# Earlier first loads and a Pool-assisted first weight group in the sorted two-stage GEMM kernel

A Trainium2 kernel in raw Bass, reviewed for correctness before it was run.

## The reference

~~~python
import numpy as np
import jax
import jax.numpy as jnp
def _softmax(x, axis=-1):
    return jax.nn.softmax(x, axis=axis)
def _gelu(x):
    return jax.nn.gelu(x, approximate=True)
def _silu(x):
    return jax.nn.silu(x)
def _sigmoid(x):
    return jax.nn.sigmoid(x)
def _layernorm(x, axis=-1, eps=1e-05):
    m = jnp.mean(x, axis=axis, keepdims=True)
    v = jnp.var(x, axis=axis, keepdims=True)
    return (x - m) / jnp.sqrt(v + eps)
def _scatter_add(tgt, idx, src, axis=0):
    return tgt.at[idx].add(src)
def _segment_sum(src, seg, n):
    return jax.ops.segment_sum(src, seg, n)
kernel_name = 'mk_cond_resid_d2_seqx_r2_6278c0'
def setup_inputs(seed: int=0):
    np.random.seed(seed)
    _w = jnp.asarray
    def _rec_inputs():
        import jax
        import jax.numpy as jnp
        _rk = jax.random.key(seed)
        x = -7.109e-05 + 0.9999 * jax.random.normal(jax.random.fold_in(_rk, 1), (32, 128, 2048), jnp.float32)
        _lenS = 128 - jax.random.randint(jax.random.fold_in(_rk, 7), (32,), 0, max(1, 128 // 4) + 1, jnp.int32)
        _lenS2 = 128 - jax.random.randint(jax.random.fold_in(_rk, 8), (32,), 0, max(1, 128 // 4) + 1, jnp.int32)
        itok_B_0_15 = jax.random.randint(jax.random.fold_in(_rk, 11), (32,), 0, 16, jnp.int32)
        itok_B_3_7 = jax.random.randint(jax.random.fold_in(_rk, 12), (32,), 3, 8, jnp.int32)
        return (x, itok_B_0_15, itok_B_3_7)
    x, itok_B_0_15, itok_B_3_7 = _rec_inputs()
    def _L0_cond_setup():
        import jax, jax.numpy as jnp
        import numpy as np
        B, C, T = (64, 128, 2048)
        S, D = (16, 128)
        key = jax.random.key(seed)
        k1, k2, k3 = jax.random.split(key, 3)
        x = jax.random.normal(k1, (B, C, T), dtype=jnp.float32)
        condition = jax.random.randint(k2, (B,), 0, S, dtype=jnp.int64)
        bound = float(np.sqrt(6.0 / C))
        weights = jax.random.uniform(k3, (S, C, D), dtype=jnp.float32, minval=-bound, maxval=bound)
        return {'x': x, 'condition': condition, 'weights': weights}
    _L0_cond_all = _L0_cond_setup()
    _L0_cond_in = {k: v for k, v in _L0_cond_all.items() if k in ('weights',)}
    del _L0_cond_all
    def _L1_cond_setup():
        import jax, jax.numpy as jnp
        import numpy as np
        MAX_LORAS, OUT, IN = (8, 2048, 2048)
        B, S = (4, 1024)
        key = jax.random.key(seed)
        k1, k2, k3 = jax.random.split(key, 3)
        x = jax.random.normal(k1, (B, S, IN), dtype=jnp.float32)
        weight = jax.random.normal(k2, (MAX_LORAS, OUT, IN), dtype=jnp.float32) * 0.02
        adapter_ids = jax.random.randint(k3, (B,), 0, MAX_LORAS, dtype=jnp.int32)
        return {'x': x, 'weight': weight, 'adapter_ids': adapter_ids}
    _L1_cond_all = _L1_cond_setup()
    _L1_cond_in = {k: v for k, v in _L1_cond_all.items() if k in ('weight',)}
    del _L1_cond_all
    return {'x': x, 'itok_B_0_15': itok_B_0_15, 'itok_B_3_7': itok_B_3_7, 'L0_cond_weights': _L0_cond_in['weights'], 'L1_cond_weight': _L1_cond_in['weight']}
def reference(x, itok_B_0_15, itok_B_3_7, L0_cond_weights, L1_cond_weight):
    import jax
    import jax.numpy as jnp
    def _L0_cond_ref(x, condition, weights):
        import jax, jax.numpy as jnp
        import numpy as np
        B, C, T = (64, 128, 2048)
        S, D = (16, 128)
        W = weights[condition]
        return jnp.einsum('bct,bcd->bdt', x, W)
    def _L1_cond_ref(x, weight, adapter_ids):
        import jax, jax.numpy as jnp
        import numpy as np
        MAX_LORAS, OUT, IN = (8, 2048, 2048)
        B, S = (4, 1024)
        w = weight[adapter_ids]
        return jnp.einsum('bsi,boi->bso', x, w)
    x = x + _L0_cond_ref(x, itok_B_0_15, L0_cond_weights)
    x = x + _L1_cond_ref(x, L1_cond_weight, itok_B_3_7)
    return x
_drawn_inputs = setup_inputs
def setup_inputs(seed=0):
    import zlib
    import numpy as np
    out = dict(_drawn_inputs(seed))
    spreads = {}
    factors = {}
    for name, (base, spread) in spreads.items():
        noise = np.random.default_rng([zlib.crc32(name.encode()), seed]).standard_normal(out[name].shape)
        drawn = base * np.exp(spread * noise) if base else spread * noise
        out[name] = jnp.asarray(drawn.astype(out[name].dtype))
    for name, factor in factors.items():
        out[name] = (out[name] * factor).astype(out[name].dtype)
    return out
~~~

## The kernel before

This version passed the check below.

~~~python
from contextlib import ExitStack
import concourse.bass as bass
from concourse import mybir
F32 = mybir.dt.float32
F32R = mybir.dt.float32r
I32 = mybir.dt.int32
ALU = mybir.AluOpType
COPY = mybir.ActivationFunctionType.Copy
AX_X = mybir.AxisListType.X
ds = bass.ds
P = 128
B = 32
T = 2048
NC = 512
CHUNKS = T // NC
STEPS = CHUNKS * B
KB = T // P
SQ = 32
QUAD = P // SQ
PIECES = 4
KP = KB // PIECES
PF = SQ * KP
XF = T // QUAD
OA = NC // SQ
WBUF = KB * NC
HALF = KP * NC // 2
MAXQ = 32
DMA = 16
def build(nc, x, cond, adapter, w0, w1, out):
    ctx = ExitStack()
    with ctx:
        def sb(name, shape, dt=F32):
            return ctx.enter_context(nc.sbuf_tensor(name, shape, dt))
        def ps(name, shape):
            return ctx.enter_context(nc.psum_tensor(name, shape, F32))
        def sem(name):
            return ctx.enter_context(nc.semaphore(name))
        w_high = sb("w_high", [P, 2 * WBUF], F32R)
        w_low = sb("w_low", [P, 2 * WBUF], F32R)
        w_nat = [sb(f"w_nat{s}", [P, OA * PF]) for s in range(2)]
        w_turn = sb("w_turn", [P, KP * NC])
        x_nat = sb("x_nat", [P, QUAD * XF])
        x_turn = sb("x_turn", [P, KB * P])
        x_high = [sb(f"x_high{s}", [P, KB * P], F32R) for s in range(2)]
        x_low = [sb(f"x_low{s}", [P, KB * P], F32R) for s in range(2)]
        z_raw = sb("z_raw", [P, NC])
        z_high = sb("z_high", [P, NC], F32R)
        z_low = sb("z_low", [P, NC], F32R)
        a_full = sb("a_full", [P, P])
        a_high = sb("a_high", [P, P], F32R)
        a_low = sb("a_low", [P, P], F32R)
        out_sb = [sb(f"out_sb{s}", [P, NC]) for s in range(2)]
        ident = sb("ident", [P, P])
        chunk_seq, counting, key_row, not_before, at_step, own, before, before_group, hot = (
            x_turn[:, i * P:(i + 1) * P] for i in range(9))
        by_group = hot[:, 0:2 * MAXQ]
        part_i = sb("part_i", [P, 1], I32)
        seq_i = sb("seq_i", [P, 1], I32)
        quad_i = sb("quad_i", [P, 1], I32)
        ids_row = sb("ids_row", [P, B], I32)
        cond_i = sb("cond_i", [P, 1], I32)
        cols = sb("cols", [P, 15])
        COLS = ["seq", "cond", "result", "group", "first_row", "first_eye", "one",
                "quad", "key", "group_key", "rank", "start", "first", "row", "next_group"]
        def col(first, last=None):
            return cols[:, COLS.index(first):COLS.index(last or first) + 1]
        SEQ, COND, RESULT, GROUP = range(4)
        step_tab = sb("step_tab", [4, STEPS + 2], I32)
        buffer_tab = sb("buffer_tab", [4, STEPS + 2], I32)
        ROW, EYE, FIRST = range(3)
        group_tab = sb("group_tab", [3, 2 * MAXQ + 2], I32)
        z_ps = [ps(f"z_ps{s}", [P, NC]) for s in range(2)]
        out_ps = ps("out_ps", [P, NC])
        group_ps, group_tab_ps, step_ps = z_ps[1][:, 0:1], z_ps[1][0:3, P:P + 2 * MAXQ], z_ps[0][0:4, 0:STEPS]
        ids_loaded = sem("ids_loaded")
        consts_made = sem("consts_made")
        sort_step = sem("sort_step")
        sort_mm = sem("sort_mm")
        group_tables = sem("group_tables")
        step_tables = sem("step_tables")
        w_loaded = [sem(f"w_loaded{s}") for s in range(2)]
        w_diag = sem("w_diag")
        w_half_turned = sem("w_half_turned")
        w_turned = sem("w_turned")
        w_rounded = sem("w_rounded")
        w_ready = sem("w_ready")
        x_loaded = sem("x_loaded")
        x_turned = sem("x_turned")
        x_high_made = sem("x_high_made")
        x_split = sem("x_split")
        a_loaded = sem("a_loaded")
        a_ready = sem("a_ready")
        a_high_made = sem("a_high_made")
        a_split = sem("a_split")
        gemm_done = sem("gemm_done")
        z_copied = sem("z_copied")
        z_split = sem("z_split")
        out_made = sem("out_made")
        out_copied = sem("out_copied")
        out_stored = [sem(f"out_stored{s}") for s in range(2)]
        block = ctx.enter_context(nc.Block())
        def by_step(eng, row, t, most, tab=step_tab):
            return eng.value_load(tab[row:row + 1, ds(t, 1)], min_val=0, max_val=most)
        def of_group(eng, row, q, most):
            return eng.value_load(group_tab[row:row + 1, ds(q, 1)], min_val=0, max_val=most)
        def count_groups(eng):
            return by_step(eng, GROUP, STEPS - 1, MAXQ - 1) + 1
        @block.sync
        def _(sp):
            sp.dma_start(ids_row[:], adapter.partition_broadcast(P)).then_inc(ids_loaded, DMA)
            sp.dma_start(cond_i[:], bass.AP(cond.tensor, 0, [[0, CHUNKS], [1, B], [1, 1]])).then_inc(ids_loaded, DMA)
            sp.wait_ge(group_tables, 1)
            rows = w1.rearrange("e o i -> (e o) i")
            def load_group(q):
                row = of_group(sp, ROW, q, rows.shape[0] - NC)
                chunk = rows[ds(row, NC), :].rearrange("(a p) i -> p a i", p=SQ)
                for m in range(PIECES):
                    s = m % 2
                    sp.wait_ge(w_turned, q * PIECES + m + 1)
                    for b in range(QUAD):
                        i0 = b * (T // QUAD) + m * PF
                        sp.dma_start(w_nat[s][b * SQ:(b + 1) * SQ, :].rearrange("p (a f) -> p a f", f=PF),
                                     chunk[:, :, i0:i0 + PF]).then_inc(w_loaded[s], DMA)
            load_group(0)
            sp.wait_ge(step_tables, 1)
            with sp.Fori(1, count_groups(sp)) as q:
                load_group(q)
        @block.gpsimd
        def _(pool):
            nc.gpsimd.memset(ident[:], 0.0).then_inc(consts_made, 1)
            nc.gpsimd.iota(chunk_seq.rearrange("p (c b) -> p c b", b=B), [[256, CHUNKS], [1, B]], channel_multiplier=0,
                           allow_small_or_imprecise_dtypes=True).then_inc(consts_made, 1)
            nc.gpsimd.iota(counting, [[1, P]], channel_multiplier=0,
                           allow_small_or_imprecise_dtypes=True).then_inc(consts_made, 1)
            nc.gpsimd.iota(part_i[:], [[0, 1]], channel_multiplier=1).then_inc(consts_made, 1)
            pool.wait_ge(consts_made, 1)
            nc.gpsimd.affine_select(out=ident[:], in_=ident[:], compare_op=ALU.not_equal, fill=1.0, base=0,
                                    pattern=[[-1, P]], channel_multiplier=1).then_inc(consts_made, 1)
            pool.wait_ge(consts_made, 5)
            def x_rest(t, s):
                pool.wait_ge(x_high_made, t + 1)
                nc.gpsimd.tensor_tensor(x_low[s][:], x_turn[:], x_high[s][:], ALU.subtract).then_inc(x_split, 1)
            def z_rest(t):
                pool.wait_ge(z_copied, 2 * t + 2)
                nc.gpsimd.tensor_tensor(z_low[:], z_raw[:], z_high[:], ALU.subtract).then_inc(z_split, 1)
            def a_parts(t):
                pool.wait_ge(a_loaded, (t + 1) * DMA)
                nc.gpsimd.tensor_tensor(a_full[:], a_full[:], ident[:], ALU.add).then_inc(a_ready, 1)
                pool.wait_ge(a_high_made, t + 1)
                nc.gpsimd.tensor_tensor(a_low[:], a_full[:], a_high[:], ALU.subtract).then_inc(a_split, 1)
            x_rest(0, 0)
            x_rest(1, 1)
            a_parts(0)
            with pool.Fori(0, STEPS // 2 - 1) as p:
                for s in (1, 0):
                    t = 2 * p + (2 - s)
                    z_rest(t - 1)
                    x_rest(t + 1, 1 - s)
                    a_parts(t)
            z_rest(STEPS - 2)
            a_parts(STEPS - 1)
            z_rest(STEPS - 1)
        @block.scalar
        def _(act):
            act.sem_inc(out_copied, 1)
            def load_x(t):
                b = by_step(act, SEQ, t, B - 1)
                for j in range(QUAD):
                    act.dma_start(x_nat[j * SQ:(j + 1) * SQ, :].rearrange("p (a f) -> p a f", a=QUAD),
                                  x[ds(b, 1), :, j * XF:(j + 1) * XF].rearrange("o (a p) f -> p (o a) f", p=SQ))\
                        .then_inc(x_loaded, DMA)
            def load_a(t):
                c = by_step(act, COND, t, w0.shape[0] - 1)
                act.dma_start(a_full[:], w0[ds(c, 1), :, :].rearrange("o c d -> (o c) d")).then_inc(a_loaded, DMA)
            def take_x(t, s):
                act.wait_ge(x_turned, t + 1)
                nc.scalar.activation(x_high[s][:], x_turn[:], COPY).then_inc(x_high_made, 1)
            def take_z(t, s):
                act.wait_ge(gemm_done, t + 2)
                nc.scalar.activation(z_raw[:], z_ps[s][:], COPY).then_inc(z_copied, 1)
                nc.scalar.activation(z_high[:], z_ps[s][:], COPY).then_inc(z_copied, 1)
            def take_out(t, s, stored):
                at = by_step(act, RESULT, t, B * P * T - NC)
                if stored is not None:
                    act.wait_ge(out_stored[s], stored * DMA)
                act.wait_ge(out_made, t + 1)
                nc.scalar.activation(out_sb[s][:], out_ps[:], COPY).then_inc(out_copied, 1)
                act.wait_ge(out_copied, t + 2)
                act.dma_start(bass.AP(out.tensor, at, [[T, P], [1, NC]]), out_sb[s][:]).then_inc(out_stored[s], DMA)
            def take_a(t):
                act.wait_ge(a_ready, t + 1)
                nc.scalar.activation(a_high[:], a_full[:], COPY).then_inc(a_high_made, 1)
            def beside(t, s, stored, more=True):
                take_z(t - 1, 1 - s)
                if more:
                    take_x(t + 1, 1 - s)
                    load_x(t + 2)
                act.wait_ge(a_split, t)
                load_a(t)
                take_out(t - 1, 1 - s, stored)
                take_a(t)
            act.wait_ge(consts_made, 5)
            nc.scalar.activation(out_sb[0][:, 0:1], ident[:, 0:1], COPY)
            act.wait_ge(step_tables, 1)
            load_x(0)
            load_a(0)
            take_x(0, 0)
            load_x(1)
            for m in range(PIECES):
                for h in range(2):
                    if h == 0:
                        act.wait_ge(w_half_turned, m + 1)
                    else:
                        act.wait_ge(w_turned, m + 3)
                    at = m * KP * NC + h * HALF
                    nc.scalar.activation(w_high[:, at:at + HALF], w_turn[:, h * HALF:(h + 1) * HALF], COPY)\
                        .then_inc(w_rounded, 1)
            take_x(1, 1)
            load_x(2)
            take_a(0)
            beside(1, 1, None)
            beside(2, 0, None)
            with act.Fori(1, STEPS // 2 - 1) as p:
                beside(2 * p + 1, 1, p)
                beside(2 * p + 2, 0, p)
            beside(STEPS - 1, 1, STEPS // 2 - 1, more=False)
            take_z(STEPS - 1, 1)
            take_out(STEPS - 1, 1, STEPS // 2 - 1)
            for s in range(2):
                act.wait_ge(out_stored[s], STEPS // 2 * DMA)
        @block.vector
        def _(dve):
            done = [0]
            def link(instruction):
                done[0] += 1
                instruction.then_inc(sort_step, 1)
                dve.wait_ge(sort_step, done[0])
            dve.sem_inc(w_turned, 2)
            nc.vector.memset(cols[:], 0.0).then_inc(sort_step, 1)
            nc.vector.memset(step_tab[:], 0).then_inc(sort_step, 1)
            done[0] = 2
            dve.wait_ge(consts_made, 5)
            nc.vector.tensor_scalar(seq_i[:], part_i[:], B - 1, None, ALU.bitwise_and).then_inc(sort_step, 1)
            nc.vector.tensor_scalar(quad_i[:], part_i[:], P - B, None, ALU.bitwise_and).then_inc(sort_step, 1)
            done[0] += 2
            dve.wait_ge(sort_step, done[0])
            nc.vector.tensor_copy(col("seq"), seq_i[:]).then_inc(sort_step, 1)
            nc.vector.tensor_copy(col("quad"), quad_i[:]).then_inc(sort_step, 1)
            nc.vector.tensor_scalar(col("result"), quad_i[:], float(NC // B), None, ALU.mult).then_inc(sort_step, 1)
            nc.vector.memset(col("one"), 1.0).then_inc(sort_step, 1)
            done[0] += 4
            dve.wait_ge(sort_step, done[0])
            link(nc.vector.scalar_tensor_tensor(out=col("result"), in0=col("seq"), scalar=float(P * T),
                                                in1=col("result"), op0=ALU.mult, op1=ALU.add))
            dve.wait_ge(ids_loaded, 2 * DMA)
            link(nc.vector.scalar_tensor_tensor(
                out=key_row.rearrange("p (c b) -> p c b", b=B),
                in0=ids_row[:].unsqueeze(1).to_broadcast([P, CHUNKS, B]), scalar=float(B),
                in1=chunk_seq.rearrange("p (c b) -> p c b", b=B), op0=ALU.mult, op1=ALU.add))
            link(nc.vector.tensor_tensor(own, key_row, ident[:], ALU.mult))
            link(nc.vector.reduce_sum(col("key"), own, AX_X))
            nc.vector.tensor_scalar(before, key_row, col("key"), None, ALU.is_lt).then_inc(sort_step, 1)
            nc.vector.tensor_tensor(col("group_key"), col("key"), col("seq"), ALU.subtract).then_inc(sort_step, 1)
            nc.vector.tensor_scalar(not_before, key_row, col("key"), None, ALU.is_ge).then_inc(sort_step, 1)
            done[0] += 3
            dve.wait_ge(sort_step, done[0])
            nc.vector.tensor_scalar(before_group, key_row, col("group_key"), None, ALU.is_lt).then_inc(sort_step, 1)
            nc.vector.reduce_sum(col("rank"), before, AX_X).then_inc(sort_step, 1)
            done[0] += 2
            dve.wait_ge(sort_step, done[0])
            link(nc.vector.reduce_sum(col("start"), before_group, AX_X))
            link(nc.vector.tensor_tensor(col("first"), col("rank"), col("start"), ALU.is_equal))
            assert done[0] == RANKED
            nc.vector.tensor_scalar(at_step, counting, col("rank"), None, ALU.is_equal).then_inc(sort_step, 1)
            nc.vector.tensor_copy(col("cond"), cond_i[:]).then_inc(sort_step, 1)
            nc.vector.tensor_scalar(col("row"), col("quad"), -float(T // B * 256 // B - NC // B), None,
                                    ALU.mult).then_inc(sort_step, 1)
            nc.vector.tensor_tensor(col("first_eye"), col("quad"), col("first"), ALU.mult).then_inc(sort_step, 1)
            done[0] += 4
            dve.wait_ge(sort_step, done[0])
            link(nc.vector.scalar_tensor_tensor(out=col("row"), in0=col("group_key"), scalar=float(T // B),
                                                in1=col("row"), op0=ALU.mult, op1=ALU.add))
            nc.vector.tensor_tensor(col("first_row"), col("row"), col("first"), ALU.mult).then_inc(sort_step, 1)
            dve.wait_ge(sort_mm, 1)
            nc.vector.tensor_scalar(col("group"), group_ps, -1.0, None, ALU.add).then_inc(sort_step, 1)
            nc.vector.tensor_copy(col("next_group"), group_ps).then_inc(sort_step, 1)
            done[0] += 3
            dve.wait_ge(sort_step, done[0])
            nc.vector.tensor_scalar(by_group[:, 0:MAXQ], counting[:, 0:MAXQ], col("group"), None,
                                    ALU.is_equal).then_inc(sort_step, 1)
            nc.vector.tensor_scalar(by_group[:, MAXQ:], counting[:, 0:MAXQ], col("next_group"), None,
                                    ALU.is_ge).then_inc(sort_step, 1)
            done[0] += 2
            assert done[0] == GROUPED
            dve.wait_ge(sort_mm, 2)
            nc.vector.tensor_copy(group_tab[:, 0:2 * MAXQ], group_tab_ps).then_inc(group_tables, 1)
            dve.wait_ge(sort_mm, 3)
            link(nc.vector.tensor_copy(step_tab[:, 0:STEPS], step_ps))
            nc.vector.tensor_scalar(buffer_tab[:], step_tab[:], 1, WBUF.bit_length() - 1, ALU.bitwise_and,
                                    ALU.logical_shift_left).then_inc(step_tables, 1)
            def add_identity(n, m, eye):
                squares = bass.AP(w_nat[m % 2], m * KP * PF, [[OA * PF, P], [PF + SQ, KP], [1, SQ]])
                one = ident[:, ds(eye, SQ)].unsqueeze(1).to_broadcast([P, KP, SQ])
                nc.vector.tensor_tensor(squares, squares, one, ALU.add).then_inc(w_diag, 1)
                dve.wait_ge(w_diag, n + 1)
            def turn(m, r0, r1):
                nat = w_nat[m % 2][:].rearrange("p (a r c) -> p r a c", r=KP, c=SQ)
                turned = w_turn[:].rearrange("p (r a c) -> p r a c", r=KP, c=SQ)
                return nc.vector.transpose(turned[:, r0:r1], nat[:, r0:r1])
            def turn_x(t):
                dve.wait_ge(x_loaded, t * (QUAD * DMA) + QUAD * DMA)
                if not (isinstance(t, int) and t == 0):
                    dve.wait_ge(x_split, t)
                nc.vector.transpose(x_turn[:].rearrange("p (k a c) -> p k a c", a=QUAD, c=SQ),
                                    x_nat[:].rearrange("p (a k c) -> p k a c", a=QUAD, c=SQ))\
                    .then_inc(x_turned, 1)
            eye = of_group(dve, EYE, 0, P - SQ)
            turn_x(0)
            for m in range(PIECES):
                dve.wait_ge(w_loaded[m % 2], (m // 2 + 1) * (QUAD * DMA))
                add_identity(m, m, eye)
                turn(m, 0, KP // 2).then_inc(w_half_turned, 1)
                turn(m, KP // 2, KP).then_inc(w_turned, 1)
                for h in range(2):
                    at = m * KP * NC + h * HALF
                    dve.wait_ge(w_rounded, 2 * m + h + 1)
                    last = nc.vector.tensor_tensor(w_low[:, at:at + HALF], w_turn[:, h * HALF:(h + 1) * HALF],
                                                   w_high[:, at:at + HALF], ALU.subtract)
                last.then_inc(w_ready, 1)
                dve.wait_ge(w_ready, m + 1)
            turn_x(1)
            def prepare(q, buf, eye, m):
                n = q * PIECES + m
                at = buf * WBUF + m * KP * NC
                high = w_high[:, at:at + KP * NC]
                low = w_low[:, at:at + KP * NC]
                dve.wait_ge(w_loaded[m % 2], (q * 2 + m // 2 + 1) * (QUAD * DMA))
                add_identity(n, m, eye)
                dve.wait_ge(w_ready, n)
                turn(m, 0, KP).then_inc(w_turned, 1)
                dve.wait_ge(w_turned, n + 3)
                nc.vector.tensor_copy(high, w_turn[:]).then_inc(w_rounded, 1)
                dve.wait_ge(w_rounded, n + PIECES + 1)
                nc.vector.tensor_tensor(low, w_turn[:], high, ALU.subtract).then_inc(w_ready, 1)
            def turn_ahead(start, end):
                with dve.If(end > start):
                    with dve.Fori(start, end) as t:
                        turn_x(t + 2)
            def beside(q, buf, first=False):
                eye = of_group(dve, EYE, q + 1, P - SQ)
                start = of_group(dve, FIRST, q + MAXQ, STEPS - 1)
                end = of_group(dve, FIRST, q + (MAXQ + 1), STEPS - 1)
                if not first:
                    dve.wait_ge(gemm_done, start + 1)
                for m in range(PIECES):
                    prepare(q + 1, buf, eye, m)
                    if m == 0:
                        turn_x(start + 2)
                    elif m < PIECES - 1:
                        with dve.If(end > start + m):
                            turn_x(start + (m + 2))
                    else:
                        turn_ahead(start + m, end)
            beside(0, 1, first=True)
            with dve.Fori(1, count_groups(dve) - 1, 2) as q:
                beside(q, 0)
                beside(q + 1, 1)
            last_start = of_group(dve, FIRST, count_groups(dve) + (MAXQ - 1), STEPS - 1)
            turn_ahead(last_start, STEPS - 1)
        @block.tensor
        def _(pe):
            pe.sem_inc(gemm_done, 1)
            pe.wait_ge(sort_step, RANKED)
            nc.tensor.matmul(group_ps, not_before, col("first"), start=True, stop=True).then_inc(sort_mm, 1)
            pe.wait_ge(sort_step, GROUPED)
            nc.tensor.matmul(group_tab_ps, col("first_row", "one"), by_group, start=True, stop=True).then_inc(sort_mm, 1)
            nc.tensor.matmul(step_ps, col("seq", "group"), at_step, start=True, stop=True).then_inc(sort_mm, 1)
            pe.wait_ge(step_tables, 1)
            def high_passes(t, s):
                q = by_step(pe, GROUP, t, MAXQ - 1)
                at = by_step(pe, GROUP, t, WBUF, buffer_tab)
                pe.wait_ge(x_high_made, t + 1)
                for k in range(KB):
                    if k % KP == 0:
                        pe.wait_ge(w_ready, q * PIECES + (k // KP + 1))
                    xs = x_high[s][:, k * P:(k + 1) * P]
                    nc.tensor.matmul(z_ps[s][:], xs, w_high[:, ds(at + k * NC, NC)], start=(k == 0), stop=False)
                    nc.tensor.matmul(z_ps[s][:], xs, w_low[:, ds(at + k * NC, NC)], start=False, stop=False)
                return at
            def low_pass(t, s, at):
                pe.wait_ge(x_split, t + 1)
                for k in range(KB):
                    xs = x_low[s][:, k * P:(k + 1) * P]
                    last = nc.tensor.matmul(z_ps[s][:], xs, w_high[:, ds(at + k * NC, NC)],
                                            start=False, stop=(k == KB - 1))
                last.then_inc(gemm_done, 1)
            def by_a(t):
                pe.wait_ge(z_split, t + 1)
                pe.wait_ge(a_split, t + 1)
                pe.wait_ge(out_copied, t + 1)
                nc.tensor.matmul(out_ps[:], a_high[:], z_high[:], start=True, stop=False)
                nc.tensor.matmul(out_ps[:], a_high[:], z_low[:], start=False, stop=False)
                nc.tensor.matmul(out_ps[:], a_low[:], z_high[:], start=False, stop=True).then_inc(out_made, 1)
            def step(t, s):
                at = high_passes(t, s)
                by_a(t - 1)
                low_pass(t, s, at)
            low_pass(0, 0, high_passes(0, 0))
            with nc.Fori(0, STEPS // 2 - 1, engines=(mybir.EngineType.PE,), hint_back_edge=True) as p:
                step(2 * p + 1, 1)
                step(2 * p + 2, 0)
            step(STEPS - 1, 1)
            by_a(STEPS - 1)
RANKED = 19
GROUPED = 29
_INS = ["x", "itok_B_0_15", "itok_B_3_7", "L0_cond_weights", "L1_cond_weight"]
def kernel(**inputs):
    import numpy as np
    import concourse.bacc as bacc
    from concourse.bass_utils import run_bass_kernel_spmd
    nc = bacc.Bacc("TRN2", target_bir_lowering=False, num_devices=1, dynamic_dma_scratch_size=1024)
    arrays, args = {}, []
    for name in _INS:
        a = np.ascontiguousarray(inputs[name])
        arrays[f"in_{name}"] = a
        args.append(nc.dram_tensor(f"in_{name}", a.shape, mybir.dt.from_np(a.dtype), kind="ExternalInput").ap())
    args.append(nc.dram_tensor("out", (B, P, T), F32, kind="ExternalOutput").ap())
    build(nc, *args)
    r = run_bass_kernel_spmd(nc, [arrays], core_ids=[0])
    return r.results[0]["out"]
~~~

## The change

The change shortens the lead-in before the first GEMM. It derives the first sequence and the first weight row directly from the smallest sort key, so the first `x` and `w1` loads start before the full group and step tables exist. GpSimd takes over the second-half `w_low` subtraction for pieces 1 to 3 of group 0, sharing that work with VectorE. PE's step 0 is rewritten with static offsets and runs high, low and remainder passes per block, so it follows the pieces as they arrive.

~~~diff
--- before.py
+++ after.py
@@ -68,23 +68,26 @@
         step_tab = sb("step_tab", [4, STEPS + 2], I32)
         buffer_tab = sb("buffer_tab", [4, STEPS + 2], I32)
         ROW, EYE, FIRST = range(3)
         group_tab = sb("group_tab", [3, 2 * MAXQ + 2], I32)
+        first_key = sb("first_key", [1, 1], I32)
+        first_tab = sb("first_tab", [1, 2], I32)
         z_ps = [ps(f"z_ps{s}", [P, NC]) for s in range(2)]
         out_ps = ps("out_ps", [P, NC])
         group_ps, group_tab_ps, step_ps = z_ps[1][:, 0:1], z_ps[1][0:3, P:P + 2 * MAXQ], z_ps[0][0:4, 0:STEPS]
         ids_loaded = sem("ids_loaded")
         consts_made = sem("consts_made")
         sort_step = sem("sort_step")
         sort_mm = sem("sort_mm")
-        group_tables = sem("group_tables")
-        step_tables = sem("step_tables")
+        first_known = sem("first_known")
+        tables_made = sem("tables_made")
         w_loaded = [sem(f"w_loaded{s}") for s in range(2)]
         w_diag = sem("w_diag")
         w_half_turned = sem("w_half_turned")
         w_turned = sem("w_turned")
         w_rounded = sem("w_rounded")
         w_ready = sem("w_ready")
+        w_helped = sem("w_helped")
         x_loaded = sem("x_loaded")
         x_turned = sem("x_turned")
         x_high_made = sem("x_high_made")
         x_split = sem("x_split")
@@ -108,24 +111,23 @@
         @block.sync
         def _(sp):
             sp.dma_start(ids_row[:], adapter.partition_broadcast(P)).then_inc(ids_loaded, DMA)
             sp.dma_start(cond_i[:], bass.AP(cond.tensor, 0, [[0, CHUNKS], [1, B], [1, 1]])).then_inc(ids_loaded, DMA)
-            sp.wait_ge(group_tables, 1)
+            sp.wait_ge(first_known, 2)
             rows = w1.rearrange("e o i -> (e o) i")
-            def load_group(q):
-                row = of_group(sp, ROW, q, rows.shape[0] - NC)
+            def load_group(q, row):
                 chunk = rows[ds(row, NC), :].rearrange("(a p) i -> p a i", p=SQ)
                 for m in range(PIECES):
                     s = m % 2
                     sp.wait_ge(w_turned, q * PIECES + m + 1)
                     for b in range(QUAD):
                         i0 = b * (T // QUAD) + m * PF
                         sp.dma_start(w_nat[s][b * SQ:(b + 1) * SQ, :].rearrange("p (a f) -> p a f", f=PF),
                                      chunk[:, :, i0:i0 + PF]).then_inc(w_loaded[s], DMA)
-            load_group(0)
-            sp.wait_ge(step_tables, 1)
+            load_group(0, sp.value_load(first_tab[:, 1:2], min_val=0, max_val=rows.shape[0] - NC))
+            sp.wait_ge(tables_made, 2)
             with sp.Fori(1, count_groups(sp)) as q:
-                load_group(q)
+                load_group(q, of_group(sp, ROW, q, rows.shape[0] - NC))
         @block.gpsimd
         def _(pool):
             nc.gpsimd.memset(ident[:], 0.0).then_inc(consts_made, 1)
             nc.gpsimd.iota(chunk_seq.rearrange("p (c b) -> p c b", b=B), [[256, CHUNKS], [1, B]], channel_multiplier=0,
@@ -148,8 +150,13 @@
                 nc.gpsimd.tensor_tensor(a_full[:], a_full[:], ident[:], ALU.add).then_inc(a_ready, 1)
                 pool.wait_ge(a_high_made, t + 1)
                 nc.gpsimd.tensor_tensor(a_low[:], a_full[:], a_high[:], ALU.subtract).then_inc(a_split, 1)
             x_rest(0, 0)
+            for m in range(1, PIECES):
+                at = m * KP * NC + HALF
+                pool.wait_ge(w_rounded, 2 * m + 2)
+                nc.gpsimd.tensor_tensor(w_low[:, at:at + HALF], w_turn[:, HALF:2 * HALF], w_high[:, at:at + HALF],
+                                        ALU.subtract).then_inc(w_helped, 1)
             x_rest(1, 1)
             a_parts(0)
             with pool.Fori(0, STEPS // 2 - 1) as p:
                 for s in (1, 0):
@@ -162,10 +169,11 @@
             z_rest(STEPS - 1)
         @block.scalar
         def _(act):
             act.sem_inc(out_copied, 1)
-            def load_x(t):
-                b = by_step(act, SEQ, t, B - 1)
+            def load_x(t, b=None):
+                if b is None:
+                    b = by_step(act, SEQ, t, B - 1)
                 for j in range(QUAD):
                     act.dma_start(x_nat[j * SQ:(j + 1) * SQ, :].rearrange("p (a f) -> p a f", a=QUAD),
                                   x[ds(b, 1), :, j * XF:(j + 1) * XF].rearrange("o (a p) f -> p (o a) f", p=SQ))\
                         .then_inc(x_loaded, DMA)
@@ -200,10 +208,11 @@
                 take_out(t - 1, 1 - s, stored)
                 take_a(t)
             act.wait_ge(consts_made, 5)
             nc.scalar.activation(out_sb[0][:, 0:1], ident[:, 0:1], COPY)
-            act.wait_ge(step_tables, 1)
-            load_x(0)
+            act.wait_ge(first_known, 2)
+            load_x(0, act.value_load(first_tab[:, 0:1], min_val=0, max_val=B - 1))
+            act.wait_ge(tables_made, 2)
             load_a(0)
             take_x(0, 0)
             load_x(1)
             for m in range(PIECES):
@@ -256,8 +265,13 @@
             link(nc.vector.scalar_tensor_tensor(
                 out=key_row.rearrange("p (c b) -> p c b", b=B),
                 in0=ids_row[:].unsqueeze(1).to_broadcast([P, CHUNKS, B]), scalar=float(B),
                 in1=chunk_seq.rearrange("p (c b) -> p c b", b=B), op0=ALU.mult, op1=ALU.add))
+            link(nc.vector.tensor_reduce(first_key[:], key_row[0:1, 0:B], AX_X, ALU.min))
+            nc.vector.tensor_scalar(first_tab[:, 0:1], first_key[:], B - 1, None, ALU.bitwise_and)\
+                .then_inc(first_known, 1)
+            nc.vector.tensor_scalar(first_tab[:, 1:2], first_key[:], 256 - B, (T // B).bit_length() - 1, ALU.bitwise_and,
+                                    ALU.logical_shift_left).then_inc(first_known, 1)
             link(nc.vector.tensor_tensor(own, key_row, ident[:], ALU.mult))
             link(nc.vector.reduce_sum(col("key"), own, AX_X))
             nc.vector.tensor_scalar(before, key_row, col("key"), None, ALU.is_lt).then_inc(sort_step, 1)
             nc.vector.tensor_tensor(col("group_key"), col("key"), col("seq"), ALU.subtract).then_inc(sort_step, 1)
@@ -292,13 +306,13 @@
                                     ALU.is_ge).then_inc(sort_step, 1)
             done[0] += 2
             assert done[0] == GROUPED
             dve.wait_ge(sort_mm, 2)
-            nc.vector.tensor_copy(group_tab[:, 0:2 * MAXQ], group_tab_ps).then_inc(group_tables, 1)
+            nc.vector.tensor_copy(group_tab[:, 0:2 * MAXQ], group_tab_ps).then_inc(tables_made, 1)
             dve.wait_ge(sort_mm, 3)
             link(nc.vector.tensor_copy(step_tab[:, 0:STEPS], step_ps))
             nc.vector.tensor_scalar(buffer_tab[:], step_tab[:], 1, WBUF.bit_length() - 1, ALU.bitwise_and,
-                                    ALU.logical_shift_left).then_inc(step_tables, 1)
+                                    ALU.logical_shift_left).then_inc(tables_made, 1)
             def add_identity(n, m, eye):
                 squares = bass.AP(w_nat[m % 2], m * KP * PF, [[OA * PF, P], [PF + SQ, KP], [1, SQ]])
                 one = ident[:, ds(eye, SQ)].unsqueeze(1).to_broadcast([P, KP, SQ])
                 nc.vector.tensor_tensor(squares, squares, one, ALU.add).then_inc(w_diag, 1)
@@ -313,23 +327,25 @@
                     dve.wait_ge(x_split, t)
                 nc.vector.transpose(x_turn[:].rearrange("p (k a c) -> p k a c", a=QUAD, c=SQ),
                                     x_nat[:].rearrange("p (a k c) -> p k a c", a=QUAD, c=SQ))\
                     .then_inc(x_turned, 1)
-            eye = of_group(dve, EYE, 0, P - SQ)
             turn_x(0)
             for m in range(PIECES):
                 dve.wait_ge(w_loaded[m % 2], (m // 2 + 1) * (QUAD * DMA))
-                add_identity(m, m, eye)
+                if m >= 2:
+                    dve.wait_ge(w_helped, m - 1)
+                add_identity(m, m, 0)
                 turn(m, 0, KP // 2).then_inc(w_half_turned, 1)
                 turn(m, KP // 2, KP).then_inc(w_turned, 1)
-                for h in range(2):
+                for h in range(2 if m == 0 else 1):
                     at = m * KP * NC + h * HALF
                     dve.wait_ge(w_rounded, 2 * m + h + 1)
                     last = nc.vector.tensor_tensor(w_low[:, at:at + HALF], w_turn[:, h * HALF:(h + 1) * HALF],
                                                    w_high[:, at:at + HALF], ALU.subtract)
                 last.then_inc(w_ready, 1)
                 dve.wait_ge(w_ready, m + 1)
             turn_x(1)
+            dve.wait_ge(w_helped, PIECES - 1)
             def prepare(q, buf, eye, m):
                 n = q * PIECES + m
                 at = buf * WBUF + m * KP * NC
                 high = w_high[:, at:at + KP * NC]
@@ -374,9 +390,9 @@
             nc.tensor.matmul(group_ps, not_before, col("first"), start=True, stop=True).then_inc(sort_mm, 1)
             pe.wait_ge(sort_step, GROUPED)
             nc.tensor.matmul(group_tab_ps, col("first_row", "one"), by_group, start=True, stop=True).then_inc(sort_mm, 1)
             nc.tensor.matmul(step_ps, col("seq", "group"), at_step, start=True, stop=True).then_inc(sort_mm, 1)
-            pe.wait_ge(step_tables, 1)
+            pe.wait_ge(tables_made, 2)
             def high_passes(t, s):
                 q = by_step(pe, GROUP, t, MAXQ - 1)
                 at = by_step(pe, GROUP, t, WBUF, buffer_tab)
                 pe.wait_ge(x_high_made, t + 1)
@@ -404,16 +420,29 @@
             def step(t, s):
                 at = high_passes(t, s)
                 by_a(t - 1)
                 low_pass(t, s, at)
-            low_pass(0, 0, high_passes(0, 0))
+            pe.wait_ge(x_high_made, 1)
+            pe.wait_ge(x_split, 1)
+            for k in range(KB):
+                if k % KP == 0:
+                    pe.wait_ge(w_ready, k // KP + 1)
+                    if k > 0:
+                        pe.wait_ge(w_helped, k // KP)
+                xs = x_high[0][:, k * P:(k + 1) * P]
+                w_block = slice(k * NC, (k + 1) * NC)
+                nc.tensor.matmul(z_ps[0][:], xs, w_high[:, w_block], start=(k == 0), stop=False)
+                nc.tensor.matmul(z_ps[0][:], xs, w_low[:, w_block], start=False, stop=False)
+                last = nc.tensor.matmul(z_ps[0][:], x_low[0][:, k * P:(k + 1) * P], w_high[:, w_block],
+                                        start=False, stop=(k == KB - 1))
+            last.then_inc(gemm_done, 1)
             with nc.Fori(0, STEPS // 2 - 1, engines=(mybir.EngineType.PE,), hint_back_edge=True) as p:
                 step(2 * p + 1, 1)
                 step(2 * p + 2, 0)
             step(STEPS - 1, 1)
             by_a(STEPS - 1)
-RANKED = 19
-GROUPED = 29
+RANKED = 20
+GROUPED = 30
 _INS = ["x", "itok_B_0_15", "itok_B_3_7", "L0_cond_weights", "L1_cond_weight"]
 def kernel(**inputs):
     import numpy as np
     import concourse.bacc as bacc
~~~

## The check

The check is the build for the chip, then a run in the instruction-level simulator with its race detector on. The run must end, and the outputs must be finite and agree with the reference within bounds. The ways it can end:

A. it passes
B. a data race: two accesses to the same memory (SBUF, PSUM or DRAM) that nothing orders, a PSUM bank conflict among them
C. a semaphore race: a wait that different increments can meet, or an increment or clear that is not ordered with a wait and can change what the wait sees
D. deadlock or hang: instructions wait on each other for ever, whether the build finds the cycle, the simulator stops, or the run times out
E. NaN or inf turns up in an output or on the way
F. wrong values: finite, but they differ from the reference by more than the check allows
G. a read of memory that was never written or still holds another tile's data, or an access out of bounds
H. the build refuses the kernel: no space, an operand or instruction that the hardware rules do not allow, or a check of the builder such as low-precision accumulation
I. the chip stops the program with an error

## The review, before the run

**`w_turn` reuse (highest risk).** For pieces 1 to 3, Pool now reads `w_turn[:, HALF:2 * HALF]`, and DVE overwrites it with the next `turn`.
- Pool waits `w_rounded >= 2 * m + 2`. ACT reaches that value only after rounding both halves of piece m.
- DVE waits `w_helped, m - 1` before pieces 2 and 3, that is 1 and 2. These cover Pool's pieces 1 and 2 and, through Pool's own wait, ACT's second-half read.
- Piece 1 needs no such wait, because DVE itself waited `w_rounded` 1 and 2 for piece 0.
- Piece 3 is covered by `dve.wait_ge(w_helped, PIECES - 1)` before `prepare(1, ...)`. Only `turn_x(1)` runs in between, and it does not touch `w_turn`.
- First halves are covered by DVE's waits on `w_rounded` 3, 5 and 7.
- The halves do split at column HALF = 1024, because `r` is the outermost free dimension of `turned` and two of its four rows are 1024 columns.

**`w_rounded` with two incrementers.** ACT supplies 1 to 8. DVE supplies 9 onward in `prepare`, which waits `n + PIECES + 1` = 9 at n = 4. DVE no longer waits for 8 itself, but Pool's third help does, and DVE waits for that help first. No wait can be met by the wrong increment.

**PE step 0.**
- `w_ready` m+1 covers all of piece 0, and the first half of later pieces.
- `w_helped` m covers the other `w_low` half and, through Pool, ACT's `w_high` half. PE waits on both at each piece boundary.
- Later steps on group 0 follow in PE program order.
- `x_high_made` 1 and `x_split` 1 precede the interleaved passes.
- There is one `start` at k = 0 and one `stop` at the last `x_low` matmul. `gemm_done` goes from 1 to 2, as `take_z(0)` expects.
- `z_ps[0]` held `step_ps`. `tables_made >= 2` follows DVE's read of it.

**First values.**
- Keys are c·256 + id·32 + b with id ≤ 7, so the smallest key is in chunk 0, columns 0 to B-1.
- `& 31` gives the sequence of rank 0.
- `(key & 224) << 6` gives id·2048, equal to the table's row for group 0 and at most 14336, below the bound 15872.
- Group 0 has `quad` 0, so the constant eye 0 is right. Its group parity selects weight buffer 0, so static offsets are right.

**Table semaphores.** `first_known` and `tables_made` each get exactly two DVE increments, and every wait asks for 2. `first_key` is linked before it is read. Neither `first_key` nor `first_tab` is written again.

**Sort counts.** Increments run 2, 4, 8, 9, 10, then 11 for the new reduce, 12, 13, 16, 18, 19, 20. So RANKED is 20. Then 24, 25, 28, 30 gives GROUPED.

**Deadlock.**
- Pool's `x_rest(0, 0)` needs ACT's `take_x(0, 0)`, which needs `turn_x(0)` and the early load.
- Pool's help needs only ACT's rounding. ACT's rounding needs only DVE's turns, and DVE's turns need the previous help.
- ACT's `take_x(1, 1)` follows its rounding loop. `turn_x(1)` needs `x_split` 1, which Pool posts before helping. There is no cycle.

**Early DMA destinations.** `x_nat` and `w_nat` have no other user during the sort. The sort scratch lives in `x_turn`, which DVE overwrites only in `turn_x(0)`, after `sort_mm` 3. The second load into `x_nat` still follows `x_turned` 1.

**Operands and space.** Pool's F32 minus F32R into F32R is the form `x_rest` already uses. The integer `tensor_scalar` pairs match `buffer_tab`. SBUF use is roughly 214 KiB per partition; the new tiles add only a few bytes, and one semaphore more.

**Numerics.** The same three products are summed, only in another order.

**Least trusted.** The least certain line is `nc.vector.tensor_reduce(first_key[:], key_row[0:1, 0:B], AX_X, ALU.min)`. It uses positional arguments and an int32 output from fp32, and the builder could object. A minimum accumulates nothing and the values are integers below 256, so it should be accepted and exact.

Chances: A 87%, B 3%, C 1%, D 2%, E 0.5%, F 1.5%, G 0.5%, H 4%, I 0.5%.

Forecast: A.

## The result

The version passed the check.

## Why

The run passed, so the changed orderings held under the race detector, and the outputs were finite and within bounds. The explanation below is read from the code. No run with a part left out is shown, and every slip named here is not run.

**`w_turn` shared by DVE, ACT and Pool.**
- For pieces 1 to 3, Pool reads the second half after `pool.wait_ge(w_rounded, 2 * m + 2)`, that is 4, 6 and 8.
- ACT posts those values only after reading that half itself, so a help increment also covers ACT's read.
- DVE waits `dve.wait_ge(w_helped, m - 1)` before turning pieces 2 and 3.
- Before piece 1 no help exists. DVE has already waited `w_rounded` 1 and 2 and done both subtractions of piece 0.
- Without the `w_helped` wait, `turn` could overwrite the half while Pool subtracts.
- Waiting for `m` instead would hang at piece 2. In DVE's order the wait stands before `turn(2, ...)`. Pool's second help needs `w_rounded` 6, and ACT posts that only after `w_turned` 5, which that same turn supplies.

**The hand-over to group 1.** `dve.wait_ge(w_helped, PIECES - 1)` does two jobs.
- It keeps `prepare(1, ...)` from overwriting piece 3 in `w_turn`.
- It keeps DVE's first increment of `w_rounded` behind ACT's eighth, because Pool's third help waits for 8. Without the line, DVE's increment could meet Pool's wait, which would be a semaphore race.

**PE step 0.**
- `w_ready` now stands for only the first half of `w_low` in pieces 1 to 3.
- `pe.wait_ge(w_helped, k // KP)` supplies the other half and, through Pool's wait, the second half of `w_high`. Without it, PE could read `w_low` before Pool had written it.
- Later steps on group 0 wait for their weights through `w_ready` and not `w_helped`. They are safe because PE passed all three help waits in step 0.
- `z_ps[0]` first held `step_ps`. The copy out of it is linked before the second `tables_made` increment, and PE waits for 2.
- One `start` opens the 48 matmuls and one `stop` closes them.

**The early values.**
- The smallest key lies in chunk 0, so it is id·32 + b and at most 255.
- The mask `B - 1` keeps b. `256 - B` is 224, and the shift is 6, giving id·2048. The table's row formula gives the same for c = 0.
- With `quad` 0 the eye is 0, and group 0 uses weight buffer 0, so the literal offsets agree with the tables.
- A shift of 5 would load the wrong weight rows.

**Counts.** The new linked reduce raises `sort_step` by one, so RANKED is 20 and GROUPED is 30. The two asserts would stop the build if either constant had stayed. `first_known` and `tables_made` get two increments each, and every wait asks for 2.

**Not settled.** The printed result gives no error size and no time, so neither the accuracy margin nor any gain in speed is known.

## On a chip

Whether the Pool help saves time on a chip is open: the Trainium skill's SBUF page says a VectorE instruction with two SBUF inputs and a GpSimd instruction that reads SBUF contend for a shared port pair, the one that starts later waiting until the other has finished. In this code DVE's subtractions and `add_identity` are of that kind and may meet Pool's subtractions. Nothing shown gives the chip's F32R results for this kernel.

## The review in hindsight

The forecast of A was right. The deciding step was to give each half of `w_turn` its readers and name the wait that frees it: "These cover Pool's pieces 1 and 2 and, through Pool's own wait, ACT's second-half read." The check that DVE's first increment of `w_rounded` cannot come before ACT's eighth closed the one place where two engines increment the same semaphore.

One step was left short. The review says "SBUF use is roughly 214 KiB per partition" and calls the new tiles small, but names no ceiling. The Trainium skill's SBUF page gives about 208 KiB usable after a 16 KiB descriptor scratch, which would be too little. What closes it is the earlier version passing with nearly the same tiles; `dynamic_dma_scratch_size=1024` in `kernel` suggests a smaller scratch, though nothing shown states its unit.

The doubt about `tensor_reduce` with positional arguments and an int32 output was fair to keep open. The pass shows that the build took it and that it led to no wrong output in this run.

## What to carry to other kernels

When part of one engine's work moves to another, list again what each old semaphore still promises. Here `w_ready` came to cover half of `w_low` in pieces 1 to 3 of group 0, and the reader, the next overwriter and the later second incrementer of `w_rounded` each needed the new semaphore `w_helped`.
When a value is computed early beside a table, derive both formulas with numbers for that entry and check that every literal replacing a lookup follows from it.
When a linked instruction is added to a counted chain, recount every threshold that other engines wait on.
